# A change to a kernel

A Trainium2 kernel in raw Bass. Each change is traced through the code before it is run; then its result is given, and at the end why.

## The inputs

From the reference program:

~~~python
kernel_name = 'mk_gnn_preln_d4_gnn_r8_cff2d5'
~~~

The reference program's inputs, by name, type and shape:

~~~text
x: float32 [256, 768]
src: int32 [8448]
dst: int32 [8448]
edge_attr_32: float32 [8448, 32]
edge_type_3: int32 [8448]
node_type_6: int32 [256]
L0_gnn_query_embs: float32 [8, 64, 768]
L0_gnn_W_rel1: float32 [3, 768, 768]
L0_gnn_W_root1: float32 [768, 768]
L0_gnn_b1: float32 [768]
L0_gnn_W_rel2: float32 [3, 768, 768]
L0_gnn_W_root2: float32 [768, 768]
L0_gnn_b2: float32 [768]
L0_gnn_Wg: float32 [768, 1536]
L0_gnn_bg: float32 [768]
L0_gnn_Wq: float32 [768, 1536]
L0_gnn_bq: float32 [768]
L1_gnn_W1: float32 [768, 768]
L1_gnn_att_src1: float32 [768]
L1_gnn_att_dst1: float32 [768]
L1_gnn_b1: float32 [768]
L1_gnn_W2: float32 [768, 768]
L1_gnn_att_src2: float32 [768]
L1_gnn_att_dst2: float32 [768]
L1_gnn_b2: float32 [768]
L2_gnn_W1: float32 [3, 768, 768]
L2_gnn_q1: float32 [768, 4]
L2_gnn_k1: float32 [768, 4]
L2_gnn_b1: float32 [768]
L2_gnn_W2: float32 [3, 768, 768]
L2_gnn_q2: float32 [768, 1]
L2_gnn_k2: float32 [768, 1]
L2_gnn_b2: float32 [768]
L3_gnn_W_type: float32 [6, 768, 768]
L3_gnn_b_type: float32 [6, 768]
L3_gnn_msg_W1: float32 [1536, 768]
L3_gnn_msg_b1: float32 [768]
L3_gnn_msg_W2: float32 [768, 768]
L3_gnn_msg_b2: float32 [768]
L3_gnn_edge_W1: float32 [32, 192]
L3_gnn_edge_b1: float32 [192]
L3_gnn_edge_W2: float32 [192, 1]
L3_gnn_edge_b2: float32 [1]
L3_gnn_agg_W1: float32 [768, 768]
L3_gnn_agg_b1: float32 [768]
L3_gnn_agg_W2: float32 [768, 768]
L3_gnn_agg_b2: float32 [768]
L3_gnn_out_W: float32 [768, 768]
L3_gnn_out_b: float32 [768]
L3_gnn_ln_g: float32 [768]
L3_gnn_ln_b: float32 [768]
~~~

## The kernel

This version passes the check below. Parts that the changes do not touch are left out, as marked.

~~~python
from contextlib import ExitStack
import numpy as np
import concourse.bass as bass
from concourse import mybir
F32 = mybir.dt.float32
F32R = mybir.dt.float32r
BF16 = mybir.dt.bfloat16
I32 = mybir.dt.int32
ALU = mybir.AluOpType
ACT = mybir.ActivationFunctionType
N, D, E, EA, H4, NREL, NTYPE = 256, 768, 8448, 32, 192, 3, 6
P = 128
NT = N // P
KB = D // P
HALF = D // 2
B, L, NB = 8, 64, N // 8
PAIRS = NB // 4
HL = L // 2
PIECES = 3
TILES = E // P
GROUP = 3
STEPS = TILES // (2 * GROUP)
# ... lines 23 to 30 left out
UNITS = (["qg0", "qg1"]
# ... lines 32 to 34 left out
def attention_jobs(name, rels, heads):
    jobs = [f"T.{name}"] + [f"{name}.{r}" for r in range(rels)] + [f"{name}.row0"]
    for h in range(heads):
# ... lines 38 to 44 stand in the diff
        + ["T.m", "m.h", "T.m.h", "msgA", "msgB", "edges",
           "T.agg", "msg2", "T.msg2", "agg1", "T.agg1", "agg2", "T.agg2", "out"])
def unit(name):
    return UNITS.index(name)
def job(name):
    return JOBS.index(name)
# ... lines 51 to 60 left out
def taken(name, who):
    return sum(readers(n)[who] for n in JOBS[:job(name) + 1])
BIASES = ["b1", "b2", "bg", "bq", "msg_b1", "agg_b1", "agg_b2", "out_b"]
TYPE_ROW = 32
ATTVEC = 2 * HEADS1
C_PAT, C_SEL = 0, PAIRS * P
# ... lines 67 to 75 stand in the diff
    col = np.arange(P)
    for j in range(PAIRS):
        node = (p[:, None] < 64) & (p[:, None] % 32 == 4 * j + col[None] // 32)
        query = (p[:, None] >= 64) & (p[:, None] % 32 == col[None] % 32)
        c[:, C_PAT + j * P:C_PAT + (j + 1) * P] = node | query
        c[:, C_RED + j * 32:C_RED + (j + 1) * 32] = np.arange(32)[None] == 4 * j + p[:, None] // 32
# ... lines 82 to 92 stand in the diff
            return ctx.enter_context(nc.sbuf_tensor(name, shape, dt))
        def sem(name):
            return ctx.enter_context(nc.semaphore(name))
        raw = sb("raw", [P, PIECES, 2, D])
        whi = sb("whi", [P, PIECES, 2, D], F32R)
        wlo = sb("wlo", [P, PIECES, 2, D], F32R)
        thi = sb("thi", [P, 2, KB, N], F32R)
        tlo = sb("tlo", [P, 2, KB, N], F32R)
        x = sb("x", [P, NT, D])
        nat = sb("nat", [P, NT, D])
        tmp = sb("tmp", [P, NT, D])
        cnt = sb("cnt", [P, NT, NREL * N])
        sel = sb("sel", [P, len(BIASES), P], F32R)
        bias = sb("bias", [P, D], F32R)
        cst = sb("cst", [P, C_END - C_ID])
        ident = cst[:, 0:P]
# ... lines 109 to 115 stand in the diff
        st6 = sb("st6", [P, NT, 2, 6])
        mv = sb("mv", [P, NT, 2])
        rstd = sb("rstd", [P, NT, 2])
        sc = sb("sc", [P, NT, NREL, ATTVEC])
# ... lines 120 to 126 stand in the diff
        sew = sb("sew", [P, NT])
        src_col = sb("src_col", [P, AHEAD], I32)
        R = sb("R", [P, 11528], F32R)
        G = sb("G", [P, 10752])
        def r(a, *dims):
            return cut(R, a, dims)
        def g(a, *dims):
            return cut(G, a, dims)
# ... lines 135 to 142 left out
        pat = r(0, PAIRS, P)
        qhi, qlo = r(1024, KB, B * L), r(4096, KB, B * L)
# ... lines 145 to 148 left out
        ohg = r(3072, 2 * GROUP, NT, P)
        ohs = r(4608, 2 * GROUP, N)
        ewp = r(6144, 2, TILES)
        msg = r(8448, 2, 2, D + 2)
        half_bias = r(7168, D)
        qraw = g(0, KB, B * L)
        cT = g(4608, NT, NREL * N)
# ... lines 156 to 164 stand in the diff
        prod = g(3072, 4, 2, D)
        psumm = raw[:, 0]
        qis = raw[:, 1, 0]
        qir = g(3072, NT, D)
        vec = g(4608, ATTVEC, D)
        escs = g(4608, 2, 2, NREL * N)
        pt = g(7680, 2 * NREL, N)
# ... lines 172 to 181 left out
        ps = ctx.enter_context(nc.psum_tensor("ps", [P, 8, 512], F32))
        def flat(j, n):
            s = 4 * (j % 2)
            return ps[:, s:s + 4, :].rearrange("p b c -> p (b c)")[:, 0:n]
# ... lines 186 to 188 left out
        def two(ap):
            return ap.rearrange("p (h c) -> p h c", h=2)
# ... lines 191 to 195 left out
        act_took = sem("act_took")
        dve_took = sem("dve_took")
        t_hi = sem("t_hi")
        t_lo = sem("t_lo")
        rows_here = sem("rows_here")
        act_step = sem("act_step")
# ... lines 202 to 211 stand in the diff
        oh_used = sem("oh_used")
        z_here = sem("z_here")
        z_read = sem("z_read")
        q_split = sem("q_split")
# ... lines 216 to 243 left out
        ty_here = sem("ty_here")
# ... lines 245 to 262 left out
        def reached(eng, s, i, per, more):
            if not isinstance(i, int):
                eng.wait_ge(s, i * per + more)
            elif i * per + more > 0:
                eng.wait_ge(s, i * per + more)
        def ready(eng, name):
            u = ends_with(name)
            if u:
                eng.wait_ge(w_used, PIECES * (unit(u) + 1))
            else:
                eng.wait_ge(aux_done, sum(ends_with(n) is None for n in JOBS[:job(name) + 1]))
        def wait_taken(eng, name):
            if readers(name)[0]:
                eng.wait_ge(act_took, taken(name, 0))
            if readers(name)[1]:
                eng.wait_ge(dve_took, taken(name, 1))
        TJOBS = [n for n in JOBS if n[:2] == "T."]
        def dots(name, k):
            rels, heads = ATT[name]
# ... lines 282 to 290 left out
        def turn(name):
            return TJOBS.index("T." + name)
        PARTNER = {"a.h": "a.root", "b.h": "b.root", "m.h": "m.h", "agg": "edges", "agg1": "agg1"}
        BY_DVE = [n[2:] for n in TJOBS if n[2:] not in PARTNER and not n.endswith("qi")]
        GATES = {"a": 0, "b": 1}
        NORMS = ["a", "gat1", "rgat1", "m", "end"]
# ... lines 297 to 302 stand in the diff
        def turns_done(eng, sems, i, l, k, a, more):
            s, per, n = turn_of(k, a)
            reached(eng, sems[s], i, per, 4 * per * l + n + more)
        def slot(k, a):
            s = turn_of(k, a)[0]
# ... lines 308 to 313 stand in the diff
                def load(u):
                    for i in range(PIECES):
                        if isinstance(u, int) and u == 0:
                            pass
                        else:
                            sp.wait_ge(w_lo, u * PIECES + (i + 1 - PIECES))
                        sp.dma_start(raw[:, i], w[bass.ds(u * PIECES + i, 1)].rearrange("o p k f -> (o p) k f")
# ... lines 321 to 326 left out
            def gate_loads(l):
                hg, qg = d["hg_parts"], d["qg_parts"]
                q = d["L0_gnn_query_embs"].rearrange("b (l a) f -> (b l) a f", a=2)
                def load(b, s):
                    st = stack[:, s].bitcast(F32)
                    for part in range(2):
                        v = hg[part][bass.ds(b * NB, NB), :].rearrange("n (a f) -> n a f", a=1)
                        sp.dma_start(st[32 * part:32 * part + 32], v.to_broadcast([NB, 2, D])).then_inc(stack_here[s], 16)
                        v = qg[part][bass.ds(b * L, L), :].rearrange("(a l) f -> l a f", a=2)
                        sp.dma_start(st[64 + 32 * part:96 + 32 * part], v).then_inc(stack_here[s], 16)
                    for k in range(4):
                        sp.dma_start(qrep[32 * k:32 * k + 32, s], q[bass.ds(b * HL, HL)]).then_inc(qrep_here[s], 16)
                sp.wait_ge(parts_stored, 16 * (2 * 2 + 2 * (l + 1)))
# ... lines 340 to 347 left out
            def gate_reload(l):
                for s in range(2):
                    sp.wait_ge(qi_stored[s], 16 * 4 * (l + 1))
                sp.dma_start(qir, d["qi"].rearrange("(t p) f -> p t f", p=P)).then_inc(qi_here, 16)
# ... lines 352 to 358 left out
            ready(sp, "out")
            sp.wait_ge(rows_here, len(BY_DVE) + 1)
            sp.dma_start(d["out"].rearrange("(t p) f -> p t f", p=P), x[:]).then_inc(out_stored, 16)
            sp.wait_ge(out_stored, 16)
        @block.gpsimd
# ... lines 364 to 376 stand in the diff
                        s = k % 2
                        turns_done(pool, mul_done, i, l, k, 0, 1)
                        turns_done(pool, mul_done, i, l, k, 1, 1)
                        reached(pool, sum_used[s], i, 8, 32 * l + k // 2)
                        pool.tensor_tensor(psumm[:, s], prod[:, k % 4, 0], prod[:, k % 4, 1], ALU.add).then_inc(sum_done[s], 1)
                gate_sums(0)
                with pool.Fori(1, B // 2) as i:
                    gate_sums(i)
            for n, name in enumerate(att_names):
                rels, heads = ATT[name]
                pool.wait_ge(rows_here, BY_DVE.index(name) + 1)
                pool.dma_start(vec[:, 0:2 * heads, :], d["att_" + name].rearrange("(o v) f -> o v f", o=1).to_broadcast([P, 2 * heads, D])).then_inc(vec_here, 16)
                pool.wait_ge(vec_here, 16 * (n + 1))
                for k in range(rels):
                    wait_taken(pool, f"{name}.{k}")
                    for o, (t, v) in enumerate(dots(name, k)[1]):
# ... lines 393 to 395 left out
                        pool.tensor_tensor(tmp[:, at % 2], xr[:, k, t], vec[:, v], ALU.mult).then_inc(dot_here, 1)
# ... lines 397 to 399 left out
            for row, place in (("L3_gnn_msg_b2", b2row), ("L3_gnn_ln_g", lng), ("L3_gnn_ln_b", lnb)):
                pool.dma_start(place, d[row].rearrange("(o f) -> o f", o=1).to_broadcast([P, D])).then_inc(late_here, 16)
            wait_taken(pool, "msgA")
            pool.dma_start(d["hA"].rearrange("(t p) f -> p t f", p=P), tmp[:]).then_inc(hA_stored, 16)
            def load_indices(i, s):
                reached(pool, ohg_here, i, 6, GROUP * (s - 1))
                pool.dma_start(ixe[:, s], d["edges"][1:2, bass.ds((i * 2 + s) * GROUP * P, GROUP * P)].to_broadcast([P, GROUP * P])).then_inc(ixe_here[s], 16)
            def set_sources(i, q):
                k = q % AHEAD
                reached(pool, gsum_here, i, 6, q + 1 - AHEAD)
                pool.tensor_copy(src_col[:, k:k + 1], idx[:, 0, bass.ds(i * 6 + q, 1)]).then_inc(src_set, 1)
                pool.wait_ge(src_set, i * 6 + (q + 1))
            def gather_sources(q):
                k = q % AHEAD
                pool.indirect_dma_start(hA[:, k], None, d["hA"], bass.IndirectOffsetOnAxis(ap=src_col[:, k:k + 1], axis=0)).then_inc(hA_here[k], 16)
            def pool_tiles(i, last):
                for q in range(6):
# ... lines 417 to 421 left out
                    pool.tensor_copy(msg[:, q % 2, :, D:D + 1], ewp[:, :, bass.ds(i * 6 + q, 1)]).then_inc(sew_here, 1)
# ... lines 423 to 438 left out
        def _(act):
            steps = [0]
            def step(ins):
                steps[0] += 1
                ins.then_inc(act_step, 1)
                act.wait_ge(act_step, steps[0])
            made = [0]
            def split_to(u, i):
                while made[0] <= PIECES * u + i and made[0] < PIECES * len(UNITS):
                    p = made[0]
                    act.wait_ge(raw_here[p % PIECES], 16 * (p // PIECES + 1))
                    if p >= PIECES:
                        act.wait_ge(w_used, p - PIECES + 1)
                    act.activation(whi[:, p % PIECES], raw[:, p % PIECES], ACT.Copy).then_inc(w_hi, 1)
                    made[0] += 1
            def columns(name, func=None):
                n = turn(name)
                ready(act, "T." + name)
                f = ACT.Relu if name in RELU_TURNS else ACT.Copy
                j = job("T." + name)
                for i in range(3):
                    src = ps[:, 4 * (j % 2) + i, :].rearrange("p (k n) -> p k n", k=2)
                    ins = act.activation(thi[:, n % 2, 2 * i:2 * i + 2], src, f)
                    ins.then_inc(t_hi, 1)
                act.wait_ge(t_hi, 3 * n + 3)
                act.sem_inc(act_took, 1)
# ... lines 465 to 494 stand in the diff
                    act.wait_ge(parts_stored, 16 * 2 * at)
                for t in range(NT):
                    ins = act.activation(two(ghi[:, t]), rows(job(name), t), ACT.Copy)
                ins.then_inc(act_took, 1)
                act.wait_ge(act_took, taken(name, 0))
                act.dma_start(dram[0], ghi.bitcast(F32)).then_inc(parts_stored, 16)
                act.wait_ge(parts_here, at + 1)
                act.dma_start(dram[1], glo.bitcast(F32)).then_inc(parts_stored, 16)
# ... lines 503 to 508 stand in the diff
                for k in range(NREL):
                    split_to(unit(f"{L_}.rel{k}") + 1, 1)
                    take(f"{L_}.rel{k}", xr[:, k, 0])
                split_to(unit(L_ + ".hg"), 1)
                take(L_ + ".root", nat[:, 0], ACT.Relu)
                columns(L_ + ".h")
# ... lines 515 to 519 left out
                def store_qi(b, s):
# ... lines 521 to 526 left out
                    act.activation(two(qis[32 * s:32 * s + 32]), ps[32 * s:32 * s + 32, 6:8, 0:HALF], ACT.Copy).then_inc(red_took, 1)
                    act.wait_ge(red_took, b + (8 * l + 1))
                    act.dma_start(d["qi"][bass.ds(b * NB, NB), :], qis[32 * s:32 * s + 32]).then_inc(qi_stored[s], 16)
# ... lines 530 to 547 left out
                for t in range(NT):
                    act.wait_ge(al_sum, NT * l + t + 1)
                    act.activation(tmp[:, t], tmp[:, t], ACT.Sigmoid).then_inc(al_here, 1)
            for n, name in enumerate(att_names):
                rels, heads = ATT[name]
                w = rels * N
                if name in NORMS:
                    norm_std(NORMS.index(name))
                columns(name)
                for k in range(rels):
                    u = unit(f"{name}.{k}")
                    split_to(u + 1, 1)
# ... lines 560 to 566 stand in the diff
                            act.wait_ge(dot_done, at)
                        act.activation(dot_copy, tmp[:, at % 2], ACT.Copy, accum_out=sc[:, t, k, v:v + 1]).then_inc(dot_done, 1)
                base = heads_before[name]
                def scores(h):
# ... lines 571 to 583 left out
                    act.sem_inc(act_took, 1)
                def exps(h):
                    hh = base + h
                    for t in range(NT):
                        e = escs[:, h % 2, t, 0:w]
                        act.wait_ge(max_here, NT * hh + t + 1)
                        act.activation(e, e, ACT.Exp, bias=mxs[:, hh % 3, t, 0:1]).then_inc(p_here, 1)
# ... lines 591 to 594 left out
                for h in range(heads):
# ... lines 596 to 598 left out
                    act.activation(pt[:, 0:2 * rels].rearrange("p a b -> p (a b)"), flat(job(f"{name}.pt{h}"), 2 * rels * N), ACT.Copy).then_inc(act_took, 1)
# ... lines 600 to 621 left out
            ins.then_inc(act_took, 1)
# ... lines 623 to 637 left out
            act.activation(two(tmp[:, 0]), rows(job("edges"), 0), ACT.Copy).then_inc(act_took, 1)
# ... lines 639 to 649 left out
        def _(dve):
            steps = [0]
            def step(ins):
                steps[0] += 1
                ins.then_inc(dve_step, 1)
                dve.wait_ge(dve_step, steps[0])
            made = [0]
            def split_to(u, i):
                while made[0] <= PIECES * u + i and made[0] < PIECES * len(UNITS):
                    p = made[0]
                    dve.wait_ge(w_hi, p + 1)
                    dve.tensor_tensor(wlo[:, p % PIECES], raw[:, p % PIECES], whi[:, p % PIECES], ALU.subtract).then_inc(w_lo, 1)
                    made[0] += 1
            def columns(name):
                n = turn(name)
                j = job("T." + name)
                for i in range(3):
                    dve.wait_ge(t_hi, 3 * n + i + 1)
                    src = ps[:, 4 * (j % 2) + i, :].rearrange("p (k n) -> p k n", k=2)
                    hi, lo = thi[:, n % 2, 2 * i:2 * i + 2], tlo[:, n % 2, 2 * i:2 * i + 2]
                    if name in RELU_TURNS:
                        ins = dve.scalar_tensor_tensor(lo, src, 0.0, hi, ALU.max, ALU.subtract)
                    else:
                        ins = dve.tensor_tensor(lo, src, hi, ALU.subtract)
                    ins.then_inc(t_lo, 1)
                dve.wait_ge(t_lo, 3 * n + 3)
                dve.sem_inc(dve_took, 1)
            def take(name, dst, relu=False, t=1):
# ... lines 678 to 682 left out
                ins.then_inc(dve_took, 1)
            def normalise(src, dst, n):
                for t in range(NT):
                    for h in range(2):
                        step(dve.bn_stats(st6[:, t, h, :], src[:, t, h * HALF:(h + 1) * HALF]))
                    step(dve.bn_aggr(mv[:, t, :], st6[:, t].rearrange("p a b -> p (a b)")))
                dve.tensor_scalar(mv[:, :, 1], mv[:, :, 1], LN_EPS, None, ALU.add).then_inc(var_here, 1)
                dve.wait_ge(std_here, n + 1)
                step(dve.reciprocal(rstd[:, :, 1], rstd[:, :, 0]))
                for t in range(NT):
                    ins = dve.tensor_scalar(dst[:, t], src[:, t], mv[:, t, 0:1], rstd[:, t, 1:2], ALU.subtract, ALU.mult)
# ... lines 694 to 726 stand in the diff
                if q >= 2:
                    edge_logit(0, q - 2)
            with dve.Fori(1, STEPS) as i:
                for q in range(6):
                    count_hot(i, q)
# ... lines 732 to 748 stand in the diff
                if at > 0:
                    dve.wait_ge(parts_stored, 16 * 2 * at)
                for t in range(NT):
                    ins = dve.tensor_tensor(two(glo[:, t]), rows(job(name), t), two(ghi[:, t]), ALU.subtract)
                    if t == 0:
                        step(ins)
                ins.then_inc(parts_here, 1)
                dve.wait_ge(parts_here, at + 1)
                dve.sem_inc(dve_took, 1)
# ... lines 758 to 763 stand in the diff
                for k in range(NREL):
                    split_to(unit(f"{L_}.rel{k}") + 1, 1)
                    take(f"{L_}.rel{k}", xr[:, k, 1])
                split_to(unit(L_ + ".hg"), 1)
                take(L_ + ".root", nat[:, 1], relu=True)
                columns(L_ + ".h")
# ... lines 770 to 774 left out
                def gate_products(i):
                    for k in range(2 * PAIRS):
# ... lines 777 to 779 left out
                        for a in range(2):
                            turns_done(dve, sig_done, i, l, k, a, 1)
                            reached(dve, sum_done[k % 2], i, 8, 32 * l + k // 2 - 1)
                            dve.tensor_tensor(two(prod[:, k % 4, a]), slot(k, a), two(qrep[:, s, a]),
                                              ALU.mult).then_inc(mul_done[turn_of(k, a)[0]], 1)
# ... lines 785 to 797 left out
                dve.sem_inc(dve_took, 1)
                step(dve.tensor_tensor(qir, qir, tmp[:], ALU.mult))
                ins = dve.tensor_tensor(tmp[:], qir, nat[:], ALU.add)
                if l == 0:
                    ins.then_inc(rows_here, 1)
# ... lines 803 to 805 left out
            for n, name in enumerate(att_names):
                rels, heads = ATT[name]
                w = rels * N
                gat = rels == 1
                if name in NORMS:
                    normalise(x, tmp, NORMS.index(name)).then_inc(rows_here, 1)
                columns(name)
                split_to(unit(f"{name}.0"), 2)
                if name == "gat1":
# ... lines 815 to 820 left out
                    counts, mask = c1, m1
                if name == "rgat1":
                    step(dve.tensor_scalar(nat[:], cnt[:], 0.0, NO_EDGE, ALU.is_equal, ALU.mult))
                    counts, mask = cnt, nat
                for k in range(rels):
                    u = unit(f"{name}.{k}")
                    split_to(u + 1, 1)
                    take(f"{name}.{k}", xr[:, k, 1])
                    dve.wait_ge(vec_here, 16 * (n + 1))
# ... lines 830 to 836 stand in the diff
                        if k < rels - 1 or o < len(own) - 1:
                            step(ins)
                ins.then_inc(sc_here, 1)
                base = heads_before[name]
                def maxima(h):
                    hh = base + h
                    mx = mxs[:, hh % 3]
                    for t in range(NT):
# ... lines 845 to 848 left out
                        dve.tensor_scalar(mx[:, t, 0:1], mx[:, t, 1:2], -1.0, None, ALU.mult).then_inc(max_here, 1)
                def weigh(h):
                    hh = base + h
                    mx = mxs[:, hh % 3]
                    for t in range(NT):
                        e = escs[:, h % 2, t, 0:w]
                        dve.wait_ge(p_here, NT * hh + t + 1)
                        dve.tensor_tensor_reduce(e, e, counts[:, t, 0:w], 1.0, 0.0, ALU.mult, ALU.add, mx[:, t, 2:3]).then_inc(pw_here, 1)
# ... lines 857 to 860 left out
                def sums(h):
                    mx = mxs[:, (base + h) % 3]
                    j = job(f"{name}.sum{h}")
                    c = D // heads
                    dve.wait_ge(brow_here, 16 * (n + 1))
                    ready(dve, f"{name}.sum{h}")
                    for t in range(NT):
                        if heads == 1:
                            o, i, b = two(tmp[:, t]), rows(j, t), two(brow)
                        else:
                            o, i, b = tmp[:, t, h * c:(h + 1) * c], ps[:, 4 * (j % 2) + 2 * t, 0:c], brow[:, h * c:(h + 1) * c]
                        ins = dve.scalar_tensor_tensor(o, i, mx[:, t, 3:4], b, ALU.mult, ALU.add)
                        if t == 0:
                            step(ins)
                    ins.then_inc(dve_took, 1)
                    dve.wait_ge(dve_took, taken(f"{name}.sum{h}", 1))
                maxima(0)
                weigh(0)
                if heads > 1:
                    maxima(1)
# ... lines 881 to 889 stand in the diff
                    for t in range(NT):
                        dve.tensor_scalar(escs[:, 0, t], tmp[:, t], 0.0, None, ALU.min).then_inc(elu_in, 1)
                    for t in range(NT):
                        dve.wait_ge(elu_exp, t + 1)
                        step(dve.scalar_tensor_tensor(tmp[:, t], tmp[:, t], 0.0, escs[:, 0, t], ALU.max, ALU.add))
                    dve.tensor_scalar(tmp[:], tmp[:], -1.0, None, ALU.add).then_inc(rows_here, 1)
                else:
                    step(dve.tensor_tensor(x[:], x[:], tmp[:], ALU.add))
            normalise(x, tmp, NORMS.index("m")).then_inc(rows_here, 1)
            dve.wait_ge(rows_here, BY_DVE.index("m") + 1)
# ... lines 900 to 903 left out
            for t in range(NTYPE):
                if t >= 2:
                    dve.wait_ge(w_used, PIECES * (unit(f"ty{t - 2}") + 1))
                dve.scalar_tensor_tensor(mhi[:, t % 2], ty, float(t), thi[:, n], ALU.is_equal, ALU.mult).then_inc(m_here, 1)
                dve.scalar_tensor_tensor(mlo[:, t % 2], ty, float(t), tlo[:, n], ALU.is_equal, ALU.mult).then_inc(m_here, 1)
# ... lines 909 to 918 left out
            def onehots(i, q):
# ... lines 920 to 924 left out
                dve.tensor_scalar(ohs[:, q], iota[:, 0:N], idf[:, 1, bass.ds(i * 6 + q, 1)], None, ALU.is_equal).then_inc(ohg_here, 1)
            def add_sources(i, q):
# ... lines 927 to 930 left out
                dve.tensor_tensor(two(gsum[:, m]), ps[:, other + 2 * m:other + 2 * m + 2, 0:HALF], two(hA[:, q % AHEAD]), ALU.add).then_inc(gsum_here, 1)
            def split_message(i, q):
                m = q % 2
                dve.wait_ge(m32_here, i * 12 + 2 * (q + 1))
                dve.tensor_tensor(msg[:, m, 1, 0:D], m32[:, m], msg[:, m, 0, 0:D], ALU.subtract).then_inc(msg_here, 1)
# ... lines 936 to 940 left out
            dve.wait_ge(act_took, taken("msgB", 0))
# ... lines 942 to 945 left out
            ins.then_inc(dve_took, 1)
# ... lines 947 to 966 left out
            dve.tensor_copy(two(tmp[:, 1]), rows(j, 1)).then_inc(dve_took, 1)
# ... lines 968 to 976 left out
            dve.sem_inc(dve_took, 1)
            dve.sem_inc(rows_here, 1)
# ... lines 979 to 986 left out
            dve.sem_inc(dve_took, 1)
            dve.sem_inc(rows_here, 1)
# ... lines 989 to 993 left out
            dve.sem_inc(dve_took, 1)
# ... lines 995 to 998 left out
            dve.tensor_tensor(x[:], x[:], nat[:], ALU.add).then_inc(rows_here, 1)
        @block.tensor
        def _(pe):
            def open_job(name):
                j = job(name)
                if j >= 2:
                    wait_upto(j - 2)
            def wait_upto(j):
                a, v = sum(readers(n)[0] for n in JOBS[:j + 1]), sum(readers(n)[1] for n in JOBS[:j + 1])
                if a:
                    pe.wait_ge(act_took, a)
                if v:
                    pe.wait_ge(dve_took, v)
            def product(u, out_job, cols_of, start, stop):
                j = job(out_job)
                for i in range(PIECES):
                    pe.wait_ge(w_lo, PIECES * u + i + 1)
                    for kk in range(2):
                        hi, lo = cols_of(i, kk)
                        k = 2 * i + kk
                        for t in range(NT):
                            o = [rows(j, t)[:, h, :] for h in range(2)]
                            for part, (lhs, ws) in enumerate(((hi, (whi, wlo)), (lo, (whi,)))):
                                for wn, w in enumerate(ws):
                                    for h in range(2):
                                        first = start and k == 0 and part == 0 and wn == 0
                                        last = stop and k == KB - 1 and part == 1
                                        ins = pe.matmul(o[h], lhs[:, t * P:(t + 1) * P], w[:, i, kk, h * HALF:(h + 1) * HALF],
                                                        start=first, stop=last)
                    ins.then_inc(w_used, 1)
# ... lines 1029 to 1035 left out
            def add_bias(out_job, lhs):
                for t in range(NT):
                    for h in range(2):
                        pe.matmul(rows(job(out_job), t)[:, h, :], lhs(t), bias[:, h * HALF:(h + 1) * HALF], start=True, stop=False)
            def picked(name):
                return lambda t: sel[:, BIASES.index(name), :]
# ... lines 1042 to 1046 left out
            def turn_rows(name):
                open_job("T." + name)
                if name in PARTNER:
                    wait_taken(pe, PARTNER[name])
                else:
                    if name.endswith(".qi"):
                        pe.wait_ge(qi_here, 16 * (GATES[name[0]] + 1))
                    else:
                        pe.wait_ge(rows_here, BY_DVE.index(name) + 1)
                src = nat if name in ("a.h", "b.h", "m.h") else qir if name.endswith("qi") else tmp
                j = job("T." + name)
                for k in range(KB):
                    for t in range(NT):
# ... lines 1060 to 1070 stand in the diff
                    for h in range(2):
                        ins = pe.matmul(rows(j, t)[:, h, :], oh[:, k, t * P:(t + 1) * P], oh[:, k, N + h * HALF:N + (h + 1) * HALF],
                                        start=start, stop=stop)
                return ins
            def edge_tile(i, q, first=False, last=False):
                s, k = q // GROUP, q % GROUP
                pe.wait_ge(oh_here, i * 6 + (q + 1))
# ... lines 1078 to 1085 stand in the diff
                for q in range(6):
# ... lines 1087 to 1112 stand in the diff
                for k in range(NREL):
                    plain(f"{L_}.rel{k}", L_)
                name = L_ + ".root"
                open_job(name)
                add_bias(name, picked("b1" if l == 0 else "b2"))
                product(unit(name), name, turned(L_), False, False)
# ... lines 1119 to 1168 left out
            for n, name in enumerate(att_names):
                rels, heads = ATT[name]
# ... lines 1171 to 1173 left out
                def row(h):
# ... lines 1175 to 1232 left out
            def scatter(i, q, first=False, last=False):
# ... lines 1234 to 1241 left out
                ins.then_inc(aux_done if last else scat_done, 1)
# ... lines 1243 to 1263 left out
def weight_stack(v):
# ... lines 1265 to 1271 left out
    return np.concatenate(out, axis=0)
def lay_out(v):
    a = {"x": v["x"], "node_type_6": v["node_type_6"], "weights": weight_stack(v), "consts": constants()}
    for n in ("L0_gnn_query_embs", "L3_gnn_edge_W2", "L3_gnn_edge_b2", "L3_gnn_msg_b2", "L3_gnn_ln_g", "L3_gnn_ln_b"):
# ... lines 1276 to 1283 stand in the diff
    names = ["L0_gnn_b1", "L0_gnn_b2", "L0_gnn_bg", "L0_gnn_bq", "L3_gnn_msg_b1", "L3_gnn_agg_b1", "L3_gnn_agg_b2", "L3_gnn_out_b"]
    for half in (0, 64):
        for i, n in enumerate(names):
            stack[half + i] = v[n]
        stack[half + TYPE_ROW:half + TYPE_ROW + NTYPE] = v["L3_gnn_b_type"]
    a["biases"] = stack
# ... lines 1290 to 1296 left out
def program(nc, arrays):
# ... lines 1298 to 1301 left out
    d["hg_parts"] = nc.dram_tensor("hg_parts", (2, N, D), F32).ap()
    d["qg_parts"] = nc.dram_tensor("qg_parts", (2, B * L, D), F32).ap()
# ... lines 1304 to 1315 left out
~~~

## The check

Each version is built for the chip and then run in the instruction-level simulator with its race detector on. The run must end, and the outputs must be finite and agree with the reference within bounds. A version can fail by a data race, a semaphore race, a deadlock, NaN or inf, wrong values, a read of memory that it has not written, or a refusal by the build. The simulator fills memory that was never written with NaN and refuses most reads of bytes that still belong to an earlier tile. The race detector takes semaphore waits and drains, with what follows from them, as order. Queue order serves between TensorE's matmuls and transposes, except in the row-tile case below; on another engine it does not order a compute instruction's write after an earlier compute instruction's read, whatever the distance. It also counts as data races, when nothing orders them, two engines on one PSUM bank and 32-partition quadrant, reads included; two matmuls from different row tiles of one tiling mode into one bank and quadrant; and two Pool instructions in which different Q7 cores both read or both write the same 16 partitions, the cores being counted from each operand's start partition. A wait on an engine's compute instruction covers its earlier compute instructions. Most reads of SBUF or PSUM bytes last written under another tensor's name are refused, padding included.

## Change 1, to the kernel above

~~~diff
--- before.py
+++ after.py
@@ -38,7 +38,7 @@
         jobs += [f"{name}.row{h + 1}"] * (h + 1 < heads) + [f"{name}.pt{h}", f"{name}.sum{h}"]
     return jobs
 ATT = {"gat1": (1, 1), "gat2": (1, 1), "rgat1": (NREL, HEADS1), "rgat2": (NREL, 1)}
-JOBS = (["T.a", "counts", "countT", "countrow", "qg0", "qg1"]
+JOBS = (["counts", "qg0", "countT", "qg1", "T.a", "countrow"]
         + ["a.rel0", "a.rel1", "a.rel2", "a.root", "T.a.h", "a.hg", "a.al1", "T.a.qi", "a.al"]
         + ["T.b", "b.rel0", "b.rel1", "b.rel2", "b.root", "T.b.h", "b.hg", "b.al1", "T.b.qi", "b.al"]
         + [j for n, (r, h) in ATT.items() for j in attention_jobs(n, r, h)]
@@ -67,9 +67,13 @@
 C_ID = C_SEL + len(BIASES) * P
 C_RED = C_ID + P
 C_IOTA = C_RED + PAIRS * 32
-C_NODE = C_IOTA + NREL * N
+C_NODE = C_IOTA + N
 C_TYPE = C_NODE + NT
-C_END = C_TYPE + 1
+C_LOW = C_TYPE + 1
+C_END = C_LOW + 1
+CODES = NREL * N
+EK = 3 * EA + 2
+EW = 256
 def constants():
     c = np.zeros((P, C_END), np.float32)
     p = np.arange(P)
@@ -82,11 +86,16 @@
     for i in range(len(BIASES)):
         c[:, C_SEL + i * P:C_SEL + (i + 1) * P] = (p % 64 == i)[:, None]
     c[:, C_ID:C_ID + P] = np.eye(P)
-    c[:, C_IOTA:C_IOTA + NREL * N] = np.arange(NREL * N)[None]
+    c[:, C_IOTA:C_IOTA + N] = np.arange(N)[None]
+    c[2 * EA:3 * EA, C_LOW] = c[3 * EA + 1, C_LOW] = -1
     for t in range(NT):
         c[:, C_NODE + t] = p + t * P
     c[:, C_TYPE] = p % 64 - TYPE_ROW
     return c
+def code_table():
+    n = np.arange(N)
+    row = np.concatenate([n + 1, -(n + 1), 512 * (n + 1), n]).astype(np.float32)
+    return np.broadcast_to(row, (P, CODES + N)).copy()
 def build(nc, d):
     with ExitStack() as ctx:
         def sb(name, shape, dt=F32):
@@ -109,7 +118,9 @@
         red = cst[:, C_RED - C_ID:C_IOTA - C_ID].rearrange("p (j c) -> p j c", c=32)
         iota = cst[:, C_IOTA - C_ID:C_NODE - C_ID]
         node_id = cst[:, C_NODE - C_ID:C_TYPE - C_ID]
-        type_id = cst[:, C_TYPE - C_ID:C_END - C_ID]
+        type_id = cst[:, C_TYPE - C_ID:C_LOW - C_ID]
+        low_rows = cst[:, C_LOW - C_ID:C_END - C_ID]
+        codes = sb("codes", [P, CODES + N], BF16)
         idx = sb("idx", [P, 3, TILES], I32)
         idf = sb("idf", [P, 2, TILES])
         ew = sb("ew", [P, TILES])
@@ -120,7 +131,7 @@
         mxs = sb("mxs", [P, 3, NT, 4])
         b2e = sb("b2e", [P, 1])
         w2e = sb("w2e", [P, H4])
-        w1e = sb("w1e", [EA + 1, H4])
+        w1e = sb("w1e", [EK, EW])
         onec = sb("onec", [P, P])
         types = sb("types", [P, N], I32)
         tyhot = sb("tyhot", [P, N], F32R)
@@ -156,9 +167,12 @@
         inv = g(6144, NREL * N)
         oh = G[:, 6912:8448].bitcast(BF16).rearrange("p (s c) -> p s c", s=GROUP)
         ea = g(8448, 2, GROUP * P)
+        craw_codes = g(9216, CODES + N)
+        eap = r(8448, 2, GROUP * P)
+        w1p = r(9216, EW)
         z1 = g(3072, GROUP, H4)
         craw = g(4608, C_ID)
-        braw = g(6912, D)
+        braw = tmp[:, 0]
         norm = g(9216, NT, NREL * N)
         xr = g(0, NREL, NT, D)
         qrep = g(0, 2, 2, D)
@@ -202,10 +216,16 @@
         dve_step = sem("dve_step")
         x_here = sem("x_here")
         cst_here = sem("cst_here")
+        raw_cst_here = sem("raw_cst_here")
         idx_here = sem("idx_here")
         edge_cst_here = sem("edge_cst_here")
         q_here = sem("q_here")
         set_up = sem("set_up")
+        bias_here = sem("bias_here")
+        codes_here = sem("codes_here")
+        w1_split = sem("w1_split")
+        ea_hi = sem("ea_hi")
+        ea_split = sem("ea_split")
         ones_set = sem("ones_set")
         ea_here = [sem(f"ea_here{s}") for s in range(2)]
         oh_here = sem("oh_here")
@@ -297,6 +317,7 @@
         RELU_TURNS = {"a", "gat1", "gat2", "rgat1", "m", "agg1"}
         att_names = list(ATT)
         heads_before = {n: sum(ATT[m][1] for m in att_names[:i]) for i, n in enumerate(att_names)}
+        Z_BANK = 4 * ((job("counts") + 1) % 2)
         def turn_of(k, a):
             n = 2 * k + a
             return n % SLOTS, (4 * PAIRS - n % SLOTS + SLOTS - 1) // SLOTS, n // SLOTS
@@ -308,6 +329,8 @@
             return ps[:, 2 * s:2 * s + 2, 0:HALF]
         @block.sync
         def _(sp):
+            sp.wait_ge(idx_here, 16)
+            sp.wait_ge(codes_here, 16)
             sp.dma_start(x[:], d["x"].rearrange("(t p) f -> p t f", p=P)).then_inc(x_here, 16)
             def weights(a, b):
                 w = d["weights"].rearrange("(u i k p) f -> (u i) p k f", i=PIECES, k=2, p=P)
@@ -364,13 +387,27 @@
         def _(pool):
             pool.memset(onec[:], 1.0).then_inc(ones_set, 1)
             pool.wait_ge(ones_set, 1)
-            def edge_attributes(i):
+            def load_attributes(i, s):
+                pool.dma_start(ea[0:EK, s, :], d["edge_attr_T"][:, bass.ds((i * 2 + s) * GROUP * P, GROUP * P)]).then_inc(ea_here[s], 16)
+            def split_attributes(i, last=False):
                 for s in range(2):
-                    reached(pool, z_here, i, 2 * GROUP, GROUP * (s - 1))
-                    pool.dma_start(ea[0:EA, s, :], d["edge_attr_T"][:, bass.ds((i * 2 + s) * GROUP * P, GROUP * P)]).then_inc(ea_here[s], 16)
-            edge_attributes(0)
-            with pool.Fori(1, STEPS) as i:
-                edge_attributes(i)
+                    pool.wait_ge(ea_hi, i * 2 + (s + 1))
+                    low = slice(EA, 2 * EA)
+                    pool.tensor_tensor(eap[low, s], ea[low, s], eap[low, s], ALU.subtract).then_inc(ea_split, 1)
+                    if not last:
+                        pool.wait_ge(ea_split, i * 2 + (s + 1))
+                        load_attributes(i + 1, s)
+            for s in range(2):
+                load_attributes(0, s)
+            split_attributes(0)
+            split_attributes(1)
+            pool.wait_ge(set_up, 4)
+            pool.tensor_tensor(bias[64:P], braw[64:P], half_bias[64:P], ALU.subtract).then_inc(bias_here, 1)
+            with pool.Fori(2, STEPS - 1) as i:
+                split_attributes(i)
+            split_attributes(STEPS - 1, last=True)
+            pool.wait_ge(q_split, 1)
+            pool.tensor_tensor(qlo, qraw, qhi, ALU.subtract).then_inc(q_split, 1)
             for l in range(2):
                 def gate_sums(i):
                     for k in range(2 * PAIRS):
@@ -465,30 +502,41 @@
             def take(name, dst, func=ACT.Copy, t=0):
                 ready(act, name)
                 act.activation(two(dst), rows(job(name), t), func).then_inc(act_took, 1)
-            act.dma_start(craw, d["consts"][:, 0:C_ID]).then_inc(cst_here, 16)
+            act.dma_start(idx[:], d["edges_by_tile"]).then_inc(idx_here, 16)
+            act.dma_start(craw_codes, d["codes"]).then_inc(codes_here, 16)
             act.dma_start(cst[:], d["consts"][:, C_ID:C_END]).then_inc(cst_here, 16)
-            act.dma_start(braw, d["biases"]).then_inc(cst_here, 16)
-            act.dma_start(idx[:], d["edges_by_tile"]).then_inc(idx_here, 16)
             act.dma_start(w1e[:], d["edge_w1b"]).then_inc(edge_cst_here, 16)
             act.dma_start(w2e[:], d["L3_gnn_edge_W2"].rearrange("f o -> o f").to_broadcast([P, H4])).then_inc(edge_cst_here, 16)
             act.dma_start(b2e[:], d["L3_gnn_edge_b2"].rearrange("(o f) -> o f", o=1).to_broadcast([P, 1])).then_inc(edge_cst_here, 16)
+            act.dma_start(craw, d["consts"][:, 0:C_ID]).then_inc(raw_cst_here, 16)
+            act.dma_start(braw, d["biases"]).then_inc(raw_cst_here, 16)
             act.dma_start(qraw, d["query_T"].rearrange("(k p) n -> p k n", p=P)).then_inc(q_here, 16)
             act.dma_start(types[:], d["node_type_6"].rearrange("(o n) -> o n", o=1).to_broadcast([P, N])).then_inc(ty_here, 16)
             def norm_std(n):
                 act.wait_ge(var_here, n + 1)
                 act.activation(rstd[:, :, 0], mv[:, :, 1], ACT.Sqrt).then_inc(std_here, 1)
-            norm_std(0)
-            columns("a")
+            def attributes(i):
+                for s in range(2):
+                    act.wait_ge(ea_here[s], i * 16 + 16)
+                    reached(act, z_here, i, 2 * GROUP, GROUP * (s - 1))
+                    act.activation(eap[0:EK, s], ea[0:EK, s], ACT.Copy).then_inc(ea_hi, 1)
+            attributes(0)
+            act.wait_ge(raw_cst_here, 32)
+            act.activation(sel[:].rearrange("p a b -> p (a b)"), craw[:, C_SEL:C_ID], ACT.Copy).then_inc(set_up, 1)
+            act.activation(bias[0:64], braw[0:64], ACT.Copy).then_inc(set_up, 1)
+            act.activation(half_bias, braw, ACT.Copy).then_inc(set_up, 1)
+            act.activation(pat.rearrange("p a b -> p (a b)"), craw[:, 0:C_SEL], ACT.Copy).then_inc(set_up, 1)
+            attributes(1)
             act.wait_ge(q_here, 16)
             act.activation(qhi, qraw, ACT.Copy).then_inc(q_split, 1)
             split_to(unit("qg0"), 2)
+            with act.Fori(2, STEPS) as i:
+                attributes(i)
             take("counts", cT[:, 0])
             act.wait_ge(z_read, TILES)
             act.wait_ge(edge_cst_here, 48)
             act.activation(ew[:], ew[:], ACT.Sigmoid, bias=b2e[:, 0:1]).then_inc(act_step, 1)
             steps[0] += 1
-            ready(act, "countT")
-            act.activation(cnt[:].rearrange("p t c -> p (t c)")[:, 0:1024], flat(job("countT"), 1024), ACT.Copy).then_inc(act_took, 1)
             def split_parts(name, dram, at):
                 ready(act, name)
                 if at > 0:
@@ -503,6 +551,12 @@
             for i in range(2):
                 split_to(unit(f"qg{i}") + 1, 1)
                 split_parts(f"qg{i}", [d["qg_parts"][part][i * N:(i + 1) * N].rearrange("(t p) f -> p t f", p=P) for part in range(2)], i)
+                if i == 0:
+                    ready(act, "countT")
+                    act.activation(cnt[:].rearrange("p t c -> p (t c)")[:, 0:1024], flat(job("countT"), 1024), ACT.Copy).then_inc(act_took, 1)
+                    split_to(unit("qg1"), 2)
+                    norm_std(0)
+            columns("a")
             for l, L_ in enumerate("ab"):
                 if l:
                     columns("b")
@@ -560,7 +614,7 @@
                     take(f"{name}.{k}", xr[:, k, 0])
                     for o, (t, v) in enumerate(dots(name, k)[1]):
                         at = shared_dots(name, k - 1) + o
-                        if o and o % 2 == 0 and k < rels - 1:
+                        if o in (0, 2, 5) and k < rels - 1:
                             split_to(*divmod(min(made[0], PIECES * (u + 2) + 1), PIECES))
                         act.wait_ge(dot_here, at + 1)
                         if at:
@@ -694,33 +748,28 @@
                     if t == 0:
                         step(ins)
                 return ins
-            dve.wait_ge(x_here, 16)
-            normalise(x, tmp, 0).then_inc(rows_here, 1)
             dve.wait_ge(idx_here, 16)
             step(dve.tensor_copy(idf[:, 0], idx[:, 0]))
-            step(dve.tensor_scalar(idf[:, 1], idx[:, 2], float(N), None, ALU.mult))
-            step(dve.tensor_tensor(idf[:, 1], idf[:, 1], idx[:, 1], ALU.add))
-            dve.wait_ge(cst_here, 48)
-            step(dve.tensor_copy(pat.rearrange("p a b -> p (a b)"), craw[:, 0:C_SEL]))
-            step(dve.tensor_copy(sel[:].rearrange("p a b -> p (a b)"), craw[:, C_SEL:C_ID]))
-            step(dve.tensor_copy(half_bias, braw))
-            step(dve.tensor_tensor(bias[:], braw, half_bias, ALU.subtract))
-            step(dve.tensor_copy(bias[0:64], braw[0:64]))
-            step(dve.memset(ea[EA:EA + 1], 1.0))
-            dve.wait_ge(ty_here, 16)
-            dve.tensor_scalar(tyhot[:], types[:], type_id, None, ALU.is_equal).then_inc(set_up, 1)
-            columns("a")
+            step(dve.tensor_scalar(idf[:, 1], idx[:, 2], 257.5, -259.5, ALU.mult, ALU.add))
+            step(dve.tensor_tensor(idf[:, 1], idf[:, 1], idx[:, 2], ALU.mult))
+            step(dve.tensor_scalar(idf[:, 1], idf[:, 1], 1.0, None, ALU.add))
+            step(dve.scalar_tensor_tensor(idf[:, 1], idx[:, 1], 1.0, idf[:, 1], ALU.add, ALU.mult))
+            dve.wait_ge(codes_here, 16)
+            step(dve.tensor_copy(codes[:], craw_codes))
             dve.wait_ge(edge_cst_here, 48)
+            dve.wait_ge(cst_here, 16)
+            step(dve.tensor_copy(w1p[0:EK], w1e[:]))
+            dve.scalar_tensor_tensor(w1p[0:EK], w1p[0:EK], low_rows[0:EK], w1e[:], ALU.mult, ALU.add).then_inc(w1_split, 1)
             def count_hot(i, q):
                 e, k = bass.ds(i * 6 + q, 1), q % GROUP
                 reached(dve, oh_used, i, 6, q - 2)
-                dve.tensor_scalar(oh[:, k, 0:N], iota[:, 0:N], idf[:, 0, e], None, ALU.is_equal)
-                dve.tensor_scalar(oh[:, k, N:], iota, idf[:, 1, e], None, ALU.is_equal).then_inc(oh_here, 1)
+                dve.tensor_scalar(oh[:, k, 0:N], codes[:, CODES:], idf[:, 0, e], None, ALU.is_equal)
+                dve.tensor_scalar(oh[:, k, N:], codes[:, 0:CODES], idf[:, 1, e], None, ALU.is_equal).then_inc(oh_here, 1)
             def edge_logit(i, q):
                 e, k = bass.ds(i * 6 + q, 1), q % GROUP
                 dve.wait_ge(z_here, i * 6 + (q + 1))
                 reached(dve, z_read, i, 6, q - 2)
-                dve.scalar_tensor_tensor(z1[:, k], ps[:, k, 0:H4], 0.0, w2e[:], ALU.max, ALU.mult,
+                dve.scalar_tensor_tensor(z1[:, k], ps[:, Z_BANK + k, 0:H4], 0.0, w2e[:], ALU.max, ALU.mult,
                                          accum_out=ew[:, e]).then_inc(z_read, 1)
             for q in range(6):
                 count_hot(0, q)
@@ -732,17 +781,8 @@
                     edge_logit(i, q - 2)
             for q in (4, 5):
                 edge_logit(STEPS - 1, q)
-            dve.wait_ge(q_split, 1)
-            dve.tensor_tensor(qlo, qraw, qhi, ALU.subtract).then_inc(q_split, 1)
             split_to(unit("qg0"), 2)
             take("counts", cT[:, 1])
-            ready(dve, "countT")
-            dve.tensor_copy(cnt[:].rearrange("p t c -> p (t c)")[:, 1024:1536], flat(job("countT"), 1536)[:, 1024:1536]).then_inc(dve_took, 1)
-            ready(dve, "countrow")
-            step(dve.tensor_scalar(two(inv), ps[:, 4 * (job("countrow") % 2):4 * (job("countrow") % 2) + 2, 0:HALF], 1.0, None, ALU.max))
-            step(dve.reciprocal(inv, inv))
-            step(dve.tensor_tensor(norm[:, 0], cT[:, 0], inv, ALU.mult))
-            dve.tensor_tensor(norm[:, 1], cT[:, 1], inv, ALU.mult).then_inc(dve_took, 1)
             def split_parts(name, at):
                 ready(dve, name)
                 dve.wait_ge(act_took, taken(name, 0))
@@ -758,6 +798,21 @@
             for i in range(2):
                 split_to(unit(f"qg{i}") + 1, 1)
                 split_parts(f"qg{i}", i)
+                if i == 0:
+                    ready(dve, "countT")
+                    dve.tensor_copy(cnt[:].rearrange("p t c -> p (t c)")[:, 1024:1536], flat(job("countT"), 1536)[:, 1024:1536]).then_inc(dve_took, 1)
+                    split_to(unit("qg1"), 2)
+                    dve.wait_ge(ty_here, 16)
+                    step(dve.tensor_scalar(tyhot[:], types[:], type_id, None, ALU.is_equal))
+                    dve.wait_ge(x_here, 16)
+                    dve.wait_ge(bias_here, 1)
+                    normalise(x, tmp, 0).then_inc(rows_here, 1)
+            columns("a")
+            ready(dve, "countrow")
+            step(dve.tensor_scalar(two(inv), ps[:, 4 * (job("countrow") % 2):4 * (job("countrow") % 2) + 2, 0:HALF], 1.0, None, ALU.max))
+            step(dve.reciprocal(inv, inv))
+            step(dve.tensor_tensor(norm[:, 0], cT[:, 0], inv, ALU.mult))
+            dve.tensor_tensor(norm[:, 1], cT[:, 1], inv, ALU.mult).then_inc(dve_took, 1)
             for l, L_ in enumerate("ab"):
                 if l:
                     columns("b")
@@ -830,7 +885,7 @@
                     wait_taken(dve, f"{name}.{k}")
                     own = dots(name, k)[0]
                     for o, (t, v) in enumerate(own):
-                        if o and o % 3 == 0 and k < rels - 1:
+                        if o in (2, 5, 8) and k < rels - 1:
                             split_to(*divmod(min(made[0], PIECES * (u + 2) + 1), PIECES))
                         ins = dve.tensor_tensor_reduce(dot_prod, xr[:, k, t], vec[:, v], 1.0, 0.0,
                                                        ALU.mult, ALU.add, sc[:, t, k, v:v + 1])
@@ -881,9 +936,9 @@
                 for h in range(heads):
                     if h + 1 < heads:
                         weigh(h + 1)
+                    sums(h)
                     if h + 2 < heads:
                         maxima(h + 2)
-                    sums(h)
                 if name == "gat1":
                     dve.sem_inc(rows_here, 1)
                 elif name == "rgat1":
@@ -1060,11 +1115,7 @@
                         o = ps[:, 4 * (j % 2) + k // 2, (k % 2) * N + t * P:(k % 2) * N + (t + 1) * P]
                         ins = pe.transpose(o, src[:, t, k * P:(k + 1) * P], ident)
                 ins.then_inc(aux_done, 1)
-            pe.wait_ge(cst_here, 48)
-            turn_rows("a")
-            pe.wait_ge(set_up, 1)
-            pe.wait_ge(edge_cst_here, 48)
-            wait_taken(pe, "T.a")
+            pe.wait_ge(w1_split, 1)
             j = job("counts")
             def count_tile(k, start, stop):
                 for t in range(NT):
@@ -1078,8 +1129,8 @@
                 count_tile(k, first, last).then_inc(aux_done if last else oh_used, 1)
                 reached(pe, z_read, i, 6, q - 2)
                 if k == 0:
-                    pe.wait_ge(ea_here[s], i * 16 + 16)
-                pe.matmul(ps[:, k, 0:H4], ea[0:EA + 1, s, k * P:(k + 1) * P], w1e[:], start=True, stop=True).then_inc(z_here, 1)
+                    pe.wait_ge(ea_split, i * 2 + (s + 1))
+                pe.matmul(ps[:, Z_BANK + k, 0:EW], eap[0:EK, s, k * P:(k + 1) * P], w1p[0:EK], start=True, stop=True).then_inc(z_here, 1)
             for q in range(6):
                 edge_tile(0, q, first=q == 0)
             with pe.Fori(1, STEPS - 1) as i:
@@ -1087,26 +1138,32 @@
                     edge_tile(i, q)
             for q in range(6):
                 edge_tile(STEPS - 1, q, last=q == 5)
+            def queries(i2):
+                name = f"qg{i2}"
+                open_job(name)
+                add_bias(name, picked("bg"))
+                product(unit(name), name, lambda i, kk: (qhi[:, 2 * i + kk, i2 * N:(i2 + 1) * N], qlo[:, 2 * i + kk, i2 * N:(i2 + 1) * N]), False, True)
+            pe.wait_ge(z_read, TILES)
+            pe.wait_ge(set_up, 4)
+            pe.wait_ge(bias_here, 1)
+            pe.wait_ge(q_split, 2)
+            queries(0)
             wait_taken(pe, "counts")
-            pe.wait_ge(z_read, TILES)
             for dt in range(NT):
                 for k in range(NREL):
                     for st in range(NT):
                         o = flat(job("countT"), 1536)[:, dt * D + k * N + st * P:dt * D + k * N + (st + 1) * P]
                         ins = pe.transpose(o, cT[:, st, k * N + dt * P:k * N + (dt + 1) * P], ident)
             ins.then_inc(aux_done, 1)
+            queries(1)
+            turn_rows("a")
+            open_job("countrow")
             pe.wait_ge(ones_set, 1)
             s = 4 * (job("countrow") % 2)
             for h in range(2):
                 for t in range(NT):
                     ins = pe.matmul(ps[:, s + h, 0:HALF], onec[:], cT[:, t, h * HALF:(h + 1) * HALF], start=t == 0, stop=t == NT - 1)
             ins.then_inc(aux_done, 1)
-            pe.wait_ge(q_split, 2)
-            for i2 in range(2):
-                name = f"qg{i2}"
-                open_job(name)
-                add_bias(name, picked("bg"))
-                product(unit(name), name, lambda i, kk: (qhi[:, 2 * i + kk, i2 * N:(i2 + 1) * N], qlo[:, 2 * i + kk, i2 * N:(i2 + 1) * N]), False, True)
             for l, L_ in enumerate("ab"):
                 if l:
                     turn_rows("b")
@@ -1276,8 +1333,10 @@
         a[n] = v[n]
     a["edges"] = np.stack([v["src"], v["dst"], v["edge_type_3"]])
     a["edges_by_tile"] = a["edges"].reshape(3, TILES, P).transpose(2, 0, 1)
-    a["edge_attr_T"] = v["edge_attr_32"].T
-    a["edge_w1b"] = np.concatenate([v["L3_gnn_edge_W1"], v["L3_gnn_edge_b1"][None]])
+    a["codes"] = code_table()
+    a["edge_attr_T"] = np.concatenate([v["edge_attr_32"].T] * 3 + [np.ones((2, E), np.float32)])
+    w1b = np.concatenate([v["L3_gnn_edge_W1"]] * 3 + [v["L3_gnn_edge_b1"][None]] * 2)
+    a["edge_w1b"] = np.concatenate([w1b, np.zeros((EK, EW - H4), np.float32)], axis=1)
     q = v["L0_gnn_query_embs"].reshape(B, HL, 2, D).transpose(3, 0, 2, 1)
     a["query_T"] = q.reshape(D, B * L)
     stack = np.zeros((P, D), np.float32)
~~~

### Trace

**Step 1. The hunks.**
- `JOBS`: counts 0, qg0 1, countT 2, qg1 3, T.a 4, countrow 5; even jobs use banks 0–3, odd jobs 4–7.
- Constants: `iota` shrinks to N; new `low_rows`, `codes` (bf16), `code_table`, `EK`=98, `EW`=256; `w1e` [98,256].
- Views: `craw_codes` G 9216–10240, `eap` R 8448–9216, `w1p` R 9216–9472, `braw` becomes `tmp[:, 0]`.
- New semaphores; `Z_BANK`=4.
- SP waits on `idx_here`, `codes_here`.
- Pool: loads `ea`, writes low halves, `bias[64:P]`, `qlo`.
- ACT: DMAs regrouped, `attributes`, four `set_up` copies, countT moved.
- ACT and DVE split cadence; `sums(h)` before `maxima(h + 2)`.
- DVE: new `idf[:, 1]`, `codes`, `w1p`; setup tail moved.
- PE: new opening wait, z matmul, job order.
- Host arrays tripled.

**Step 2. Codes.** The factor 257.5t²−259.5t+1 gives 1, −1, 512 for t=0,1,2 (1030−519+1), matching the rows n+1, −(n+1), 512(n+1). With n+1 ≤ 256 all are exact in bf16, and the ranges are disjoint. `codes[:, CODES:]` holds n for `idf[:, 0]`. `codes_here` 16 precedes the copy and a `step` follows it.

**Step 3. Split product.** `low_rows` is −1 on rows 64–95 and 97. `w1p` = hi·low_rows + `w1e`: rows 0–63 and 96 get `w1e`, rounded to float32r; rows 64–95 and 97 get w−hi. `eap` rows 0–31 and 64–95 are hi, 32–63 lo, 96–97 ones. The sum is hi·Whi + lo·Whi + hi·Wlo + b. All three SBUF inputs start at partition 0. Output `0:EW` is 256 columns in one bank; columns 192–255 of `w1e` are loaded zeros. The values hold.

**Step 4. Attribute ring.** STEPS = 66//6 = 11.
- ACT (i,s) waits `ea_here[s]` ≥ 16(i+1); each slot has one load in flight, the next issued after `ea_split` ≥ 2i+s+1, which follows `ea_hi` 2i+s+1. So ACT's and Pool's reads of `ea` precede the reload.
- `eap` rewrite waits `z_here` ≥ 6i+3(s−1): (0,s) none; (1,0) 3; (1,1) 6; (10,1) 60. Those are the last matmuls of trip i−1 on slot s.
- PE waits `ea_split` 2i+s+1 at k=0; last value 22. Pool runs i=0,1,2..9,10, giving 22.
- Consecutive Pool subtractions on partitions 32–63: each non-final one is followed by the `ea_split` wait. All operands start at 32, so the cores agree. The final pair has no wait, but the same cores serve the same partitions on different slots.
- `bias[64:P]` starts at 64 with count 64, after the wait `ea_split` 4. Is it ordered with the next subtraction (i=2, s=0)? No wait lies between, but the partitions are 64–127 against 32–63: disjoint.
- `qlo` subtraction over 0–127 follows (10,0) and (10,1) with only `q_split` ≥ 1 between, which ACT raised early. Counting cores from the start partition, the subtraction on 32–63 uses cores 0 and 1 for partitions 32–47 and 48–63; the `qlo` instruction serves those partitions with cores 2 and 3. Both read and both write partitions 32–63.

**Step 5. Is that Pool pair ordered?** With `last=True` the line `pool.wait_ge(ea_split, i * 2 + (s + 1))` is skipped. The waits Pool passes afterwards are `ea_hi` ≥ 22 (before s=1) and `q_split` ≥ 1. `ea_hi` 22 follows `z_here` ≥ 60 and `ea_here[1]` 176, covering `ea_split` up to 20 only. `q_split` 1 comes from ACT after `attributes(1)`. Nothing covers `ea_split` 21 or 22 before `pool.tensor_tensor(qlo, qraw, qhi, ...)`. The Trainium skill, GPSIMD Engine Reference, states that consecutive Pool instructions are no barrier between Q7 cores. The check's rule names different cores both reading or both writing the same 16 partitions, without a condition on bytes. The bytes are disjoint (G 8448+ against G 0–3072, R 8448+ against R 1024–7168). By the rule as worded this pair is an unordered conflict.

The `bias` pair, under the same counting, puts cores 0–3 on 64–127 and cores 0–1 on 32–63: no shared partitions, so step 4 stands. `gate_sums` follows much later, behind `mul_done` waits.

**Step 6. ACT setup.** `raw_cst_here` 32 is the full count of two DMAs. `set_up` ≥ 4 is waited in full by Pool and PE. `craw` (G 4608 onward) is read before `cT` and `oh` overlap? `craw` spans `C_ID` = 8·128+8·128 = 2048, so G 4608–6656; `oh` starts at 6912, which explains moving `braw`. `cT` (4608–6144) half 1, 5376–6144, is written by DVE `take("counts")` after PE's last edge tile, which needs `ea_split` 22, and Pool passed `set_up` 4 earlier. Closed. `qraw` 0–3072 and `z1` 3072–3648 are disjoint. `half_bias` R 7168–7936 misses `qlo` 4096–7168 and `eap`.

**Step 7. `braw` in `tmp`.** Readers: ACT copies and Pool's subtraction. `normalise(x, tmp, 0)` follows `bias_here` ≥ 1, which follows `set_up` 4. Closed by those two waits.

**Step 8. PSUM.** Counts sit in banks 0–3, z in 4–6. The z ring keeps `z_read` ≥ 6i+q−2. `queries(0)` (banks 4–7) follows `z_read` 66. countT (0–3) follows `wait_taken(pe, "counts")`. `queries(1)` waits job 1 taken, `turn_rows("a")` job 2, countrow job 3. ACT reads countT columns 0–1023 (banks 0,1), DVE 1024–1535 (bank 2). ACT takes counts, qg0, countT, qg1, T.a in `JOBS` order; DVE the same plus countrow. ACT's countT increment follows its own wait on `taken("qg0", 0)`; DVE's follows a `sem_inc`, and `ready` for countT depends on the counts increment.

**Step 9. Deadlock?** ACT `split_to(qg0, 2)` makes pieces 0–2 with no `w_used` wait. `split_to(1, 1)` makes pieces 3,4, needing `w_used` 1,2 from `queries(0)`, which needs DVE's pieces 0–2, made after the edge loop. Piece 5 needs `w_used` 3. `norm_std(0)` waits on DVE's `normalise`, reached after countT and piece 5; DVE's `std_here` wait is then met. `split_to(2, 1)` needs `w_used` 4,5 from `queries(1)`, whose pieces exist. No cycle. The cadence hunks cap `made` at 3(u+2)+1 as before; the `dots` lengths and the attention waits on ACT and PE are left out, so those hunks and the `sums`/`maxima` swap cannot be followed further. `mxs` slots (h)%3 and (h+2)%3 differ.

**Step 10. Removed waits.** PE's `cst_here` is covered through `w1_split`, as DVE waits `cst_here` 16 first. `tyhot` is stepped before `rows_here` 1, which PE waits in `turn_rows("a")`. `norm` (G 9216+) overwrites `craw_codes` long after its stepped copy. `norm` written under countrow's `dve_took`; its consumer's wait is left out. `count_hot`'s first write of `oh` keeps its `oh_used` wait.

**Step 11. Weighing.** Values, counts, banks and liveness check out. The one open finding is step 5: the last two low-half subtractions on partitions 32–63 and the full-width `qlo` subtraction have no completion wait between them, and use different cores on those partitions by the check's counting. It occurs on every schedule. The doubt is whether the detector also demands overlapping bytes; if so the version likely passes. The forecast is a data race on Pool at the end of the edge loop.

Verdict before the run: it fails with a data race (chance of passing: 40 in 100).

### Result

The version failed with a data race.

~~~text
RaceCondition: Serialization hazard (Pool instruction with Q7 core 0 reading SBUF partitions 32-47 then Pool instruction with Q7 core 2 reading SBUF partitions 32-47): the earlier instruction is Pool instruction #51 and engine Pool is only synchronized with Pool instructions through #48 when the current instruction issues; two Q7 cores both reading, or both writing, the same 16 SBUF partitions at the same time can corrupt data and hang the Pool engine (seen on trn2 hardware). Make the Pool engine wait for the earlier instruction's completion before it issues the current one.
Earlier instruction:
I-449 :  PL TensorTensor wait:S[ea_hi]>=22 out=[dt.float32r@R_set+377728:[[11528, 32], [1, 384]]] in=[dt.float32@G_set+352896:[[10752, 32], [1, 384]], dt.float32r@R_set+377728:[[11528, 32], [1, 384]]] op=AluOpType.subtract  update:S[ea_split]++1
Current instruction:
I-451 :  PL TensorTensor wait:S[q_split]>=1 out=[dt.float32r@R_set+4096:[[11528, 128], [1, 3072]]] in=[dt.float32@G_set:[[10752, 128], [1, 3072]], dt.float32r@R_set+1024:[[11528, 128], [1, 3072]]] op=AluOpType.subtract  update:S[q_split]++1
~~~

## Trying a fix

Step 5 found this: I-449 is the subtraction that waits `ea_hi` 22, I-451 the `qlo` subtraction; cores 0 and 2 read partitions 32-47. Pool is synchronized only through #48, short of #51. Pool must wait for `ea_split` 2 × 11 = 22 before `qlo`.

~~~diff
--- before.py
+++ after.py
@@ -407,4 +407,5 @@
                 split_attributes(i)
             split_attributes(STEPS - 1, last=True)
+            pool.wait_ge(ea_split, 2 * STEPS)
             pool.wait_ge(q_split, 1)
             pool.tensor_tensor(qlo, qraw, qhi, ALU.subtract).then_inc(q_split, 1)
~~~

The wait for `ea_split` 22 completes both final subtractions, and the earlier `bias` subtraction, before `qlo` issues. The count is exact: two increments in each of 11 trips, all issued before the wait. None depends on `qlo`, so no cycle arises. Later printed Pool computations start at partition 0 and keep the same cores. The remaining doubt is a second fault in the reordered setup or the left-out attention waits. Chance of passing: 76 in 100.

The patched version passed the check.

The run confirms that waiting for `ea_split` 22 clears the Pool race, and the check found no second fault behind it; the patched version was not run on a chip. The patch cures the fault. It gives up only the overlap of `qlo` with the last two subtractions and keeps the whole change. The attention hunks passed along with the rest and were not tested alone.

## Why change 1 failed

The deciding rule comes from the check: two Q7 cores, counted from each operand's start partition, may not both read or both write the same 16 partitions unordered, even where the bytes are disjoint. Before the change VectorE computed `qlo`, so this Pool pair did not exist. Inside the loop, the wait skipped under `last=True` completes each subtraction. The message says that such a pair can corrupt data and hang the Pool engine, as seen on trn2.

The trace in hindsight. Steps 4 and 5 decided it: step 4 named cores 0–1 against 2–3, and step 5 the skipped `ea_split` wait under `last=True` and the coverage to 20. Step 10 has one false remark: "first write of `oh` keeps its `oh_used` wait". For i=0, q=0 the value is −2, so `reached` emits no wait; the first is at q=3, value 1. In step 4, "No wait lies between" holds for completion waits only: the wait for `ea_hi` 5 lies there, but it counts ACT's copies and not the `bias` subtraction. The result settles the doubt of step 11: the detector needs no overlapping bytes. Step 8 rested on the left-out `rows` and `readers`; step 9 left the attention hunks open, since some of their waits are not printed. The patched version passed with those hunks in place.

To carry over. When two Pool compute instructions both read, or both write, the same 16 partitions through operands whose start partitions give them to different Q7 cores, check that a wait or an explicit drain orders the later one after the completion of the earlier one, even with disjoint bytes. Look first at a peeled last trip that skips the loop's own wait.
